# A change to a kernel

A Trainium2 kernel in Tile. Each change is traced through the code before it is run; then its result is given, and at the end why.

## The inputs

From the reference program:

~~~python
kernel_name = 'mk_adj_preln_d4_adj_128_38d3dd'
~~~

The reference program's inputs, by name, type and shape:

~~~text
x: float32 [64, 256, 128]
adj: float32 [256, 256]
L0_gnn_b_lin: float32 [256]
L0_gnn_a: float32 [256]
L1_gnn_Wi: float32 [128, 128]
L1_gnn_bi: float32 [128]
L1_gnn_We: float32 [256, 1]
L1_gnn_be: float32 [1]
L1_gnn_Wn: float32 [256, 128]
L1_gnn_bn: float32 [128]
L1_gnn_Wm: float32 [256, 128]
L1_gnn_bm: float32 [128]
L2_gnn_q: float32 [128, 128]
L2_gnn_k: float32 [128, 128]
L2_gnn_v: float32 [128, 128]
L3_gnn_w3_w: float32 [128, 256]
L3_gnn_w3_b: float32 [128]
L3_gnn_u3_w: float32 [128, 128]
L3_gnn_u3_b: float32 [128]
L3_gnn_w4_w: float32 [128, 256]
L3_gnn_w4_b: float32 [128]
L3_gnn_w5_w: float32 [128, 256]
L3_gnn_w5_b: float32 [128]
L3_gnn_u5_w: float32 [128, 128]
L3_gnn_u5_b: float32 [128]
~~~

## The kernel

This version passes the check below.

~~~python
from contextlib import ExitStack
import concourse.bass as bass
import concourse.tile as tile
from concourse import mybir
from concourse.masks import make_identity
from concourse._compat import with_exitstack
F32 = mybir.dt.float32
AF = mybir.ActivationFunctionType
ALU = mybir.AluOpType
AX = mybir.AxisListType
P = 128
N = 256
NB = 2
W = NB * N
G = 2 * NB
LN_EPS = 1e-5
FLT_MAX = 3.4028234663852886e38
STEPS = 5
INV_SQRT_D = 1.0 / (128.0 ** 0.5)
AFTER_PE = 3
def flat(t):
    return t.rearrange("p a b -> p (a b)")
class Load:
    TILES = {"dve": 1132, "act": 1604, "pool": 1800}
    def __init__(self):
        self.dve = 0.0
        self.act = 0.0
        self.pool = 0.0
    def take(self):
        e = min(self.TILES, key=lambda k: getattr(self, k) + self.TILES[k])
        setattr(self, e, getattr(self, e) + self.TILES[e])
        return e
@with_exitstack
def kernel_body(ctx: ExitStack, tc: tile.TileContext, ins: dict, out: bass.AP):
    nc = tc.nc
    x = ins["x"]
    adj = ins["adj"]
    n_groups = x.shape[0] // NB
    const = ctx.enter_context(tc.tile_pool(name="const", bufs=1))
    ps_a = ctx.enter_context(tc.tile_pool(name="ps_a", bufs=1, space=bass.MemoryType.PSUM))
    ps_b = ctx.enter_context(tc.tile_pool(name="ps_b", bufs=2, space=bass.MemoryType.PSUM))
    ps_h = ctx.enter_context(tc.tile_pool(name="ps_h", bufs=1, space=bass.MemoryType.PSUM))
    ps_s2 = ctx.enter_context(tc.tile_pool(name="ps_s2", bufs=2, space=bass.MemoryType.PSUM))
    ps_e = ctx.enter_context(tc.tile_pool(name="ps_e", bufs=2, space=bass.MemoryType.PSUM))
    def psum(shape, name):
        return ps_b.tile(shape, F32, tag="ps_b", name=name)
    def psum_a(shape, name):
        return ps_a.tile(shape, F32, tag="ps_a", name=name)
    def psum_h(shape, name):
        return ps_h.tile(shape, F32, tag="ps_h", name=name)
    ident = const.tile([P, P], F32, name="ident")
    make_identity(nc, ident)
    ones = const.tile([P, P], F32, name="ones")
    nc.gpsimd.memset(ones, 1.0)
    neg_half = const.tile([P, 2 * NB], F32, name="neg_half")
    nc.gpsimd.memset(neg_half, -0.5)
    def column(name, queue):
        v = ins[name]
        t = const.tile([P, v.shape[0] // P], F32, name="c_" + name)
        queue.dma_start(out=t, in_=v.rearrange("(c p) -> p c", p=P))
        return t
    adj_n = const.tile([P, 2, N], F32, name="adj_n")
    nc.sync.dma_start(out=adj_n, in_=adj.rearrange("(c p) m -> p c m", p=P))
    a_col = column("L0_gnn_a", nc.scalar)
    blin = column("L0_gnn_b_lin", nc.scalar)
    wi = const.tile([P, P], F32, name="wi")
    nc.sync.dma_start(out=wi, in_=ins["L1_gnn_Wi"])
    we = const.tile([P, 2], F32, name="we")
    nc.scalar.dma_start(out=we, in_=ins["L1_gnn_We"].rearrange("(c p) o -> p (c o)", p=P))
    wn1 = const.tile([P, P + 1], F32, name="wn1")
    nc.sync.dma_start(out=wn1[:, 0:P], in_=ins["L1_gnn_Wn"][0:P, :])
    wn2 = const.tile([P, P], F32, name="wn2")
    nc.sync.dma_start(out=wn2, in_=ins["L1_gnn_Wn"][P : 2 * P, :])
    wm = const.tile([P, 2, P], F32, name="wm")
    nc.sync.dma_start(out=wm, in_=ins["L1_gnn_Wm"].rearrange("(c p) o -> p c o", p=P))
    bi = column("L1_gnn_bi", nc.scalar)
    bn = column("L1_gnn_bn", nc.scalar)
    bm_bc = const.tile([P, P], F32, name="bm_bc")
    nc.scalar.dma_start(out=bm_bc, in_=ins["L1_gnn_bm"].partition_broadcast(P))
    be_bc = const.tile([P, 1], F32, name="be_bc")
    nc.scalar.dma_start(out=be_bc, in_=ins["L1_gnn_be"].partition_broadcast(P))
    vw = const.tile([P, P], F32, name="vw")
    nc.sync.dma_start(out=vw, in_=ins["L2_gnn_v"])
    biases = {k: column("L3_gnn_" + k, nc.scalar) for k in ("w3_b", "u3_b", "w4_b", "w5_b", "u5_b")}
    with tc.tile_pool(name="setup", bufs=2) as setup:
        adj_t = const.tile([P, 2, N], F32, name="adj_t")
        t_ps = psum([P, 2, N], "adj_t_ps")
        for mc in range(2):
            for c in range(2):
                nc.tensor.transpose(
                    t_ps[:, mc, bass.ts(c, P)], adj_n[:, c, bass.ts(mc, P)], ident
                )
        nc.vector.tensor_copy(adj_t, t_ps)
        mask_h = const.tile([P, 2, N], F32, name="mask_h")
        zero_h = setup.tile([P, 2, N], F32, name="zero_h")
        nc.vector.tensor_scalar(zero_h, adj_t, 0.0, 0.5 * 0.005, ALU.is_equal, ALU.mult)
        nc.vector.scalar_tensor_tensor(mask_h, adj_t, 0.5, zero_h, ALU.mult, ALU.add)
        a_win = const.tile([P, 2, 63], F32, name="a_win")
        nc.vector.memset(a_win, 0.0)
        a_rep = setup.tile([P, 2, P], F32, name="a_rep")
        nc.vector.memset(a_rep, 0.2)
        for c in range(2):
            nc.vector.tensor_scalar(
                a_win[:, c, 31:32], a_col[:, c : c + 1], 0.8, None, ALU.mult
            )
            nc.vector.tensor_scalar(
                a_rep[:, c, :], a_rep[:, c, :], a_col[:, c : c + 1], None, ALU.mult
            )
        v2_ps = psum([P, P], "v2_ps")
        for c in range(2):
            nc.tensor.matmul(
                v2_ps, lhsT=adj_n[:, c, P : 2 * P], rhs=a_rep[:, c, :],
                start=(c == 0), stop=(c == 1),
            )
        v2_rep = const.tile([P, P], F32, name="v2_rep")
        nc.vector.tensor_copy(v2_rep, v2_ps)
        wt_rep = const.tile([P, P], F32, name="wt_rep")
        nc.vector.memset(wt_rep, 1.0)
        nc.vector.tensor_scalar(wt_rep, wt_rep, we[:, 1:2], None, ALU.mult)
        nc.vector.tensor_copy(wn1[:, P : P + 1], we[:, 0:1])
        be_h = const.tile([P, 1], F32, name="be_h")
        nc.vector.tensor_scalar(be_h, be_bc, 0.5, None, ALU.mult)
        def load_t(name):
            t = setup.tile(list(ins[name].shape), F32, tag="raw", name="raw_" + name, bufs=4)
            nc.sync.dma_start(out=t, in_=ins[name])
            return t
        def transposed(src, name, scale=None):
            tp = psum([P, P], name + "_ps")
            nc.tensor.transpose(tp, src, ident)
            t = const.tile([P, P], F32, name=name)
            if scale is None:
                nc.vector.tensor_copy(t, tp)
            else:
                nc.vector.tensor_scalar(t, tp, scale, None, ALU.mult)
            return t
        q_t = transposed(load_t("L2_gnn_q"), "q_t")
        k_t = transposed(load_t("L2_gnn_k"), "k_t")
        qk_ps = psum([P, P], "qk_ps")
        nc.tensor.matmul(qk_ps, lhsT=q_t, rhs=k_t, start=True, stop=True)
        qk = const.tile([P, P], F32, name="qk")
        nc.vector.tensor_copy(qk, qk_ps)
        ws = {}
        for k in ("w3_w", "w4_w", "w5_w"):
            raw = load_t("L3_gnn_" + k)
            s = setup.tile([P, P], F32, tag="wsum", name="sum_" + k)
            nc.vector.tensor_tensor(s, raw[:, 0:P], raw[:, P : 2 * P], ALU.add)
            ws[k] = transposed(s, "t_" + k)
        u3_t = transposed(load_t("L3_gnn_u3_w"), "u3_t")
        u5_th = transposed(load_t("L3_gnn_u5_w"), "u5_th", 0.5)
        w34_t = const.tile([P, P], F32, name="w34_t")
        nc.vector.tensor_tensor(w34_t, ws["w3_w"], ws["w4_w"], ALU.subtract)
        def bias_sum(a, b, scale, name):
            t = const.tile([P, 1], F32, name=name)
            nc.vector.tensor_tensor(t, biases[a], biases[b], ALU.add)
            if scale != 1.0:
                nc.vector.tensor_scalar(t, t, scale, None, ALU.mult)
            return t
        bz = bias_sum("w3_b", "u3_b", 0.5, "bz")
        br = bias_sum("w4_b", "u3_b", 0.5, "br")
        bh = bias_sum("w5_b", "u5_b", 1.0, "bh")
    rp = ctx.enter_context(tc.tile_pool(name="relu", bufs=8))
    ap = ctx.enter_context(tc.tile_pool(name="act0", bufs=2))
    bp = ctx.enter_context(tc.tile_pool(name="act", bufs=1))
    sp = ctx.enter_context(tc.tile_pool(name="small", bufs=4))
    x_g = x.rearrange("(g b) (c p) f -> g p (b c) f", b=NB, p=P)
    out_g = out.rearrange("(g b) (c p) f -> g p (b c) f", b=NB, p=P)
    load = Load()
    def dve(n, fast=False):
        load.dve += 130 + n * 0.521 if fast else 100 + n * 1.042
        return nc.vector
    def act(n):
        load.act += 190 + n * 0.833
        return nc.scalar
    def ln_relu(pool, xt, tag, ln):
        st = sp.tile([P, G, 6], F32, tag=tag + "_st", name="bst", bufs=2)
        mv = sp.tile([P, G, 2], F32, tag=tag + "_mv", name="bmv", bufs=2)
        for g in range(G):
            dve(P).bn_stats(st[:, g, :], xt[:, g, :])
            if g & 1 or pool is ap:
                yield 1
        for g in range(G):
            dve(6).bn_aggr(mv[:, g, :], st[:, g, :])
        ve = sp.tile([P, G], F32, tag=tag + "_ve", name="bve", bufs=2)
        dve(G).tensor_scalar(ve, mv[:, :, 1], LN_EPS, None, ALU.add)
        h = pool.tile([P, G, P], F32, tag=ln, name=tag, bufs=3 if pool is ap else 1)
        dve(W).tensor_tensor(h, xt, mv[:, :, 0:1].to_broadcast([P, G, P]), ALU.subtract)
        yield 3
        rstd = sp.tile([P, G], F32, tag=tag + "_rs", name="brs", bufs=2)
        load.pool += 1300
        nc.gpsimd.tensor_tensor(rstd, ve, neg_half, ALU.pow)
        yield 2
        dve(W).scalar_tensor_tensor(
            h, h, 0.0, rstd.unsqueeze(2).to_broadcast([P, G, P]), ALU.max, ALU.mult
        )
        yield 1
        return h
    def mm(out, lhsT, rhs, **flags):
        for c in range(4):
            nc.tensor.matmul(
                out[bass.ts(c, 32), :], lhsT=lhsT[:, bass.ts(c, 32)], rhs=rhs, **flags
            )
    def tr(out, src):
        mm(out, lhsT=src, rhs=ident, start=True, stop=True)
    def transpose_blocks(pool, src, tag, space):
        tp = space([P, G, P], tag + "_ps")
        for g in range(G):
            tr(tp[:, g, :], src[:, g, :])
        yield AFTER_PE
        t = pool.tile([P, G, P], F32, tag=tag, name=tag)
        act(W).copy(t, tp)
        yield 1
        return t
    def load_x(g):
        xt = ap.tile([P, G, P], F32, tag="xt", name="xt", bufs=5)
        nc.sync.dma_start(out=xt, in_=x_g[g])
        return xt
    def head(xt, to):
        h = yield from ln_relu(ap, xt, "h0", "h0")
        h_t = yield from transpose_blocks(ap, h, "h0t", psum_h)
        s1 = ap.tile([P, 2, W], F32, tag="s1", name="s1")
        s1n = ap.tile([P, 2, W], F32, tag="s1n", name="s1n")
        for ec in range(2):
            p = psum_h([P, W], "s1_ps")
            mm(
                p, lhsT=adj_t[:, 0, bass.ts(ec, P)], rhs=flat(h_t), start=True, stop=True
            )
            yield AFTER_PE
            dve(W).tensor_scalar(s1[:, ec, :], p, blin[:, ec : ec + 1], None, ALU.add)
            dve(W, True).tensor_scalar(s1n[:, ec, :], s1[:, ec, :], -1.0, None, ALU.mult)
            yield 1
        to.update(h=h, h_t=h_t, s1=s1, s1n=s1n)
    def senders(b, of, to):
        p = ps_s2.tile([P, 2, N], F32, tag="s2_ps", name="s2_ps")
        for ec in range(2):
            mm(
                p[:, ec, :], lhsT=adj_t[:, 1, bass.ts(ec, P)],
                rhs=flat(of["h_t"][:, 2 * b : 2 * b + 2, :]), start=True, stop=True,
            )
        yield AFTER_PE
        s2 = ap.tile([P, 2, N], F32, tag="s2", name="s2")
        act(W).copy(s2, p)
        to.update(s2_ps=p, s2=s2)
        yield 1
    def pairs(b, of, snd, to):
        s1, s1n, h_t, s2, s2_ps = of["s1"], of["s1n"], of["h_t"], snd["s2"], snd["s2_ps"]
        s1n_v = s1n[:, :, bass.ts(b, N)].rearrange("p c (k g t) -> p c g k t", k=2, g=4)
        e_ps = ps_e.tile([P, 2, N], F32, tag="e", name="e_ps")
        mm(flat(e_ps), lhsT=ident, rhs=flat(adj_n), start=True, stop=False)
        for ic in range(2):
            mm(
                e_ps[:, ic, :], lhsT=v2_rep, rhs=flat(h_t[:, 2 * b : 2 * b + 2, :]),
                start=False, stop=False,
            )
        for t in range(32):
            for ec in range(2):
                r = rp.tile([P, 4, 2, N], F32, tag="r", name="r")
                for g2 in range(2):
                    who = load.take()
                    if who == "dve":
                        nc.vector.tensor_tensor(
                            r[:, 2 * g2 : 2 * g2 + 2, :, :],
                            s2_ps[:, ec : ec + 1, :].unsqueeze(1).to_broadcast([P, 2, 2, N]),
                            s1n_v[:, ec, 2 * g2 : 2 * g2 + 2, :, t : t + 1].to_broadcast(
                                [P, 2, 2, N]
                            ),
                            ALU.max,
                        )
                        continue
                    for g in (2 * g2, 2 * g2 + 1):
                        for ic in range(2):
                            i = b * N + ic * P + 32 * g + t
                            if who == "act":
                                nc.scalar.activation(
                                    r[:, g, ic, :], s2[:, ec, :], AF.Relu, bias=s1[:, ec, i : i + 1]
                                )
                            else:
                                nc.gpsimd.tensor_scalar(
                                    r[:, g, ic, :], s2[:, ec, :], FLT_MAX, s1n[:, ec, i : i + 1],
                                    ALU.min, ALU.max,
                                )
                for g in range(4):
                    nc.tensor.matmul(
                        e_ps[bass.ts(g, 32), :, :].rearrange("p a b -> p (a b)"),
                        lhsT=a_win[:, ec, 31 - t : 63 - t], rhs=flat(r[:, g, :, :]),
                        start=False, stop=(t == 31 and ec == 1),
                    )
                yield
        to["e_ps"] = e_ps
    def softmax0(b, of, e_ps, xt, x1):
        h = of["h"]
        nmax = sp.tile([P, 2], F32, tag="nmax", name="nmax")
        dve(W).tensor_reduce(nmax, e_ps, AX.X, ALU.max, negate=True)
        yield 1
        pm = ap.tile([P, 2, N], F32, tag="pm", name="pm")
        rs = sp.tile([P, 2], F32, tag="rs", name="rs")
        for ic in range(2):
            act(N + 60).activation(
                pm[:, ic, :], e_ps[:, ic, :], AF.Exp, bias=nmax[:, ic : ic + 1],
                accum_out=rs[:, ic : ic + 1],
            )
            yield 1
        rh = sp.tile([P, 2], F32, tag="rh", name="rh")
        dve(2).tensor_scalar(rh, rs, 2.0, None, ALU.mult)
        dve(2).reciprocal(rh, rh)
        pt_ps = psum_h([P, 2, N], "pt_ps")
        for jc in range(2):
            for ic in range(2):
                tr(
                    pt_ps[:, jc, bass.ts(ic, P)], pm[:, ic, bass.ts(jc, P)]
                )
        yield AFTER_PE
        pt = ap.tile([P, 2, N], F32, tag="pt", name="pt")
        dve(W).tensor_copy(pt, pt_ps)
        yield 1
        o_ps = psum_h([P, 2, P], "o0_ps")
        sg = ap.tile([P, 2, P], F32, tag="sg", name="sg")
        for ic in range(2):
            for jc in range(2):
                mm(
                    o_ps[:, ic, :], lhsT=pt[:, jc, bass.ts(ic, P)], rhs=h[:, b * 2 + jc, :],
                    start=(jc == 0), stop=(jc == 1),
                )
        yield AFTER_PE
        for ic in range(2):
            act(P).activation(sg[:, ic, :], o_ps[:, ic, :], AF.Tanh, scale=rh[:, ic : ic + 1])
        yield 1
        dve(N, True).tensor_scalar(sg, sg, 0.5, 0.5, ALU.mult, ALU.add)
        dve(N).tensor_tensor(x1[:, bass.ts(b, 2), :], xt[:, bass.ts(b, 2), :], sg, ALU.add)
        yield 1
    def elu(p, bias, tag):
        mn = bp.tile([P, W], F32, tag="elu_m", name="elu_m")
        dve(W).tensor_scalar(mn, p, bias, 0.0, ALU.add, ALU.min)
        yield 1
        rl = bp.tile([P, W], F32, tag="elu_r", name="elu_r")
        act(W).activation(rl, p, AF.Relu, bias=bias)
        ex = bp.tile([P, W], F32, tag="elu_e", name="elu_e")
        act(W).activation(ex, mn, AF.Exp)
        yield 1
        o = bp.tile([P, W], F32, tag=tag, name=tag)
        dve(W).scalar_tensor_tensor(o, ex, -1.0, rl, ALU.add, ALU.add)
        yield 1
        return o
    def layer1(x1):
        h = yield from ln_relu(bp, x1, "h1", "h")
        h_t = yield from transpose_blocks(bp, h, "h_t", psum_a)
        xh_ps = psum_a([P, W], "xh_ps")
        mm(xh_ps, lhsT=wi, rhs=flat(h_t), start=True, stop=True)
        yield AFTER_PE
        xh_t = yield from elu(xh_ps, bi, "xh_t")
        y = bp.tile([P, G, P], F32, tag="y1", name="y1")
        a_src = sp.tile([P, G], F32, tag="a_src", name="a_src")
        for b in range(NB):
            y_ps = psum_a([P, 2, P + 1], "y1_ps")
            for c in range(2):
                mm(
                    y_ps[:, c, :], lhsT=xh_t[:, bass.ts(2 * b + c, P)], rhs=wn1,
                    start=True, stop=True,
                )
            yield AFTER_PE
            dve(2).tensor_scalar(
                a_src[:, bass.ts(b, 2)], y_ps[:, :, P], 0.5, be_h, ALU.mult, ALU.add
            )
            act(N).copy(y[:, bass.ts(b, 2), :], y_ps[:, :, 0:P])
            yield 1
        tgt_ps = psum_a([P, W], "tgt_ps")
        mm(tgt_ps, lhsT=wt_rep, rhs=xh_t, start=True, stop=True)
        x1b = bp.tile([P, G, P], F32, tag="x1b", name="x1b")
        dve(W).tensor_tensor(x1b, x1, bm_bc.unsqueeze(1).to_broadcast([P, G, P]), ALU.add)
        yield AFTER_PE
        ths, e_ts = [], []
        for b in range(NB):
            th = bp.tile([P, 2, N], F32, tag="th", name="th", bufs=2)
            for jc in range(2):
                act(N).activation(
                    th[:, jc, :], tgt_ps[:, bass.ts(b, N)], AF.Tanh,
                    bias=a_src[:, 2 * b + jc : 2 * b + jc + 1], scale=0.5,
                )
            ths.append(th)
        yield 1
        for b in range(NB):
            e_t = bp.tile([P, 2, N], F32, tag="e_t", name="e_t", bufs=2)
            dve(W).scalar_tensor_tensor(e_t, ths[b], 1.0, mask_h, ALU.add, ALU.mult)
            e_ts.append(e_t)
        yield 1
        rsum_ps = psum_a([P, W], "rsum_ps")
        for b in range(NB):
            for jc in range(2):
                mm(
                    rsum_ps[:, bass.ts(b, N)], lhsT=ones, rhs=e_ts[b][:, jc, :],
                    start=(jc == 0), stop=(jc == 1),
                )
        yield AFTER_PE
        self_t = bp.tile([P, W], F32, tag="elu_m", name="self_t")
        dve(W).tensor_tensor(self_t, rsum_ps, xh_t, ALU.mult)
        yield 1
        rc_ps = psum_a([P, W], "rc_ps")
        for b in range(NB):
            for jc in range(2):
                mm(
                    rc_ps[:, bass.ts(b, N)], lhsT=y[:, b * 2 + jc, :], rhs=e_ts[b][:, jc, :],
                    start=(b == 0 and jc == 0), stop=False, skip_group_check=True,
                )
        mm(rc_ps, lhsT=wn2, rhs=self_t, start=False, stop=True, skip_group_check=True)
        yield AFTER_PE
        rc_t = yield from elu(rc_ps, bn, "rc_t")
        o1_ps = psum_a([P, G, P], "o1_ps")
        for g in range(G):
            mm(
                o1_ps[:, g, :], lhsT=rc_t[:, bass.ts(g, P)], rhs=wm[:, 0, :], start=True, stop=False
            )
            mm(
                o1_ps[:, g, :], lhsT=xh_t[:, bass.ts(g, P)], rhs=wm[:, 1, :], start=False, stop=True
            )
        yield AFTER_PE
        x2 = bp.tile([P, G, P], F32, tag="x2", name="x2")
        dve(W).tensor_tensor(x2, o1_ps, x1b, ALU.add)
        yield 1
        return x2
    def layer2(x2):
        h = yield from ln_relu(bp, x2, "h2", "h")
        h_t = yield from transpose_blocks(bp, h, "h_t", psum_a)
        g_ps = psum_a([P, W], "g_ps")
        mm(g_ps, lhsT=qk, rhs=flat(h_t), start=True, stop=True)
        yield AFTER_PE
        g_t = bp.tile([P, W], F32, tag="g_t", name="g_t")
        act(W).copy(g_t, g_ps)
        yield 1
        hv_ps = psum_a([P, G, P], "hv_ps")
        for g in range(G):
            mm(hv_ps[:, g, :], lhsT=h_t[:, g, :], rhs=vw, start=True, stop=True)
        yield AFTER_PE
        hv = bp.tile([P, G, P + 1], F32, tag="hv", name="hv")
        nc.gpsimd.memset(hv[:, :, P : P + 1], 1.0)
        dve(W).tensor_copy(hv[:, :, 0:P], hv_ps)
        yield 1
        x3 = bp.tile([P, G, P], F32, tag="x3", name="x3", bufs=2)
        pms = []
        for b in range(NB):
            s_ps = psum_a([P, 2, N], "s2_ps")
            for mc in range(2):
                mm(
                    s_ps[:, mc, :], lhsT=h_t[:, b * 2 + mc, :], rhs=g_t[:, bass.ts(b, N)],
                    start=True, stop=True,
                )
            yield AFTER_PE
            tn = bp.tile([P, 2, N], F32, tag="th", name="tn", bufs=2)
            act(W).activation(tn, s_ps, AF.Tanh, scale=INV_SQRT_D / 8.0)
            act(W).activation(tn, tn, AF.Exp, scale=8.0)
            yield 1
            pm = bp.tile([P, 2, N], F32, tag="e_t", name="pm2", bufs=2)
            dve(W).tensor_tensor(pm, tn, adj_t, ALU.mult)
            pms.append(pm)
        for b in range(NB):
            o_ps = psum_a([P, 2, P + 1], "o2_ps")
            for c in range(2):
                for mc in range(2):
                    mm(
                        o_ps[:, c, :], lhsT=pms[b][:, mc, bass.ts(c, P)], rhs=hv[:, b * 2 + mc, :],
                        start=(mc == 0), stop=(mc == 1),
                    )
            yield AFTER_PE
            rv = sp.tile([P, 2], F32, tag="rv", name="rv")
            dve(2).reciprocal(rv, o_ps[:, :, P])
            for c in range(2):
                dve(P + 60).scalar_tensor_tensor(
                    x3[:, b * 2 + c, :], o_ps[:, c, 0:P], rv[:, c : c + 1],
                    x2[:, b * 2 + c, :], ALU.mult, ALU.add,
                )
            yield 1
        return x3
    def layer3(x3, hn, h_t):
        hf = flat(h_t)
        for step in range(STEPS):
            m_ps = psum([P, W], "m_ps")
            for b in range(NB):
                for mc in range(2):
                    mm(
                        m_ps[:, bass.ts(b, N)], lhsT=hn[:, b * 2 + mc, :], rhs=adj_t[:, mc, :],
                        start=(mc == 0), stop=(mc == 1),
                    )
            g_ps = psum([P, W], "gate_ps")
            mm(g_ps, lhsT=u3_t, rhs=hf, start=True, stop=False)
            yield AFTER_PE
            m_t = bp.tile([P, W], F32, tag="m_t", name="m_t")
            act(W).copy(m_t, m_ps)
            yield 1
            mm(g_ps, lhsT=ws["w4_w"], rhs=m_t, start=False, stop=True)
            hv_ps = psum([P, W], "hv3_ps")
            mm(hv_ps, lhsT=ws["w5_w"], rhs=m_t, start=True, stop=False)
            yield AFTER_PE
            t_r = bp.tile([P, W], F32, tag="t_r", name="t_r")
            act(W).activation(t_r, g_ps, AF.Tanh, bias=br, scale=0.5)
            yield 1
            rh2 = bp.tile([P, W], F32, tag="rh2", name="rh2")
            dve(W).scalar_tensor_tensor(rh2, t_r, 1.0, hf, ALU.add, ALU.mult)
            yield 1
            mm(
                g_ps, lhsT=w34_t, rhs=m_t, start=False, stop=True, skip_group_check=True
            )
            mm(hv_ps, lhsT=u5_th, rhs=rh2, start=False, stop=True)
            yield AFTER_PE
            t_z = bp.tile([P, W], F32, tag="t_z", name="t_z")
            act(W).activation(t_z, g_ps, AF.Tanh, bias=bz, scale=0.5)
            cand = bp.tile([P, W], F32, tag="cand", name="cand")
            act(W).activation(cand, hv_ps, AF.Tanh, bias=bh)
            yield 1
            df = bp.tile([P, W], F32, tag="df", name="df")
            dve(W).tensor_tensor(df, cand, hf, ALU.subtract)
            zd = bp.tile([P, W], F32, tag="zd", name="zd")
            dve(W).scalar_tensor_tensor(zd, t_z, 1.0, df, ALU.add, ALU.mult)
            hf_new = bp.tile([P, W], F32, tag="hf", name="hf", bufs=2)
            dve(W).scalar_tensor_tensor(hf_new, zd, 0.5, hf, ALU.mult, ALU.add)
            hf = hf_new
            yield 1
            if step < STEPS - 1:
                hn = yield from transpose_blocks(bp, hf.rearrange("p (g n) -> p g n", g=G), "hn", psum)
        tp = psum([P, G, P], "y_ps")
        for g in range(G):
            tr(tp[:, g, :], hf[:, bass.ts(g, P)])
        yield AFTER_PE
        y = bp.tile([P, G, P], F32, tag="y", name="y")
        dve(W).tensor_tensor(y, tp, x3, ALU.add)
        return y
    def first_rest(g, x1):
        x2 = yield from layer1(x1)
        x3 = yield from layer2(x2)
        hn = yield from ln_relu(bp, x3, "h3", "h3")
        h_t = yield from transpose_blocks(bp, hn, "h3t", psum_a)
        chain3.add(last_rest(g, x3, hn, h_t))
    def last_rest(g, x3, hn, h_t):
        y = yield from layer3(x3, hn, h_t)
        nc.sync.dma_start(out=out_g[g], in_=y)
    def drain(piece):
        for _ in piece:
            pass
    class Chain:
        def __init__(self):
            self.queue, self.wait = [], 0
        def add(self, piece):
            self.queue.append(piece)
        def tick(self):
            self.wait -= 1
            while self.queue and self.wait <= 0:
                try:
                    self.wait = next(self.queue[0])
                except StopIteration:
                    self.queue.pop(0)
        def finish(self):
            while self.queue:
                drain(self.queue.pop(0))
            self.wait = 0
    def start(chain, piece):
        chain.add(piece)
        return
        yield
    chain0, chain12, chain3 = Chain(), Chain(), Chain()
    with tc.manual_schedule():
        xts = [load_x(g) for g in range(min(3, n_groups))]
        made, sent = {}, {}
        drain(head(xts[0], made))
        drain(senders(0, made, sent))
        for g in range(n_groups):
            of, made = made, {}
            x1 = ap.tile([P, G, P], F32, tag="x1", name="x1", bufs=3)
            if g + 3 < n_groups:
                xts.append(load_x(g + 3))
            for b in range(NB):
                snd, sent, e = sent, {}, {}
                if b == 0:
                    chain0.add(senders(1, of, sent))
                    if g + 1 < n_groups:
                        chain0.add(head(xts[g + 1], made))
                elif g + 1 < n_groups:
                    chain0.add(senders(0, made, sent))
                for _ in pairs(b, of, snd, e):
                    chain3.tick()
                    chain12.tick()
                    chain0.tick()
                chain0.finish()
                chain0.add(softmax0(b, of, e["e_ps"], xts[g], x1))
            chain0.add(start(chain12, first_rest(g, x1)))
        chain0.finish()
        chain12.finish()
        chain3.finish()
_INS = [
    "x", "adj", "L0_gnn_b_lin", "L0_gnn_a",
    "L1_gnn_Wi", "L1_gnn_bi", "L1_gnn_We", "L1_gnn_be", "L1_gnn_Wn", "L1_gnn_bn", "L1_gnn_Wm", "L1_gnn_bm",
    "L2_gnn_q", "L2_gnn_k", "L2_gnn_v",
    "L3_gnn_w3_w", "L3_gnn_w3_b", "L3_gnn_u3_w", "L3_gnn_u3_b", "L3_gnn_w4_w", "L3_gnn_w4_b",
    "L3_gnn_w5_w", "L3_gnn_w5_b", "L3_gnn_u5_w", "L3_gnn_u5_b",
]
_OUT_SHAPE = (64, 256, 128)
def kernel(**inputs):
    import numpy as _np
    import concourse.bacc as _bacc
    import concourse.tile as _tile
    from concourse import mybir as _mybir
    from concourse.bass_utils import run_bass_kernel_spmd as _run
    nc = _bacc.Bacc("TRN2", target_bir_lowering=False, num_devices=1)
    arrays, args = {}, {}
    for name in _INS:
        a = _np.ascontiguousarray(inputs[name])
        arrays[f"in_{name}_dram"] = a
        args[name] = nc.dram_tensor(
            f"in_{name}_dram", a.shape, _mybir.dt.from_np(a.dtype), kind="ExternalInput"
        ).ap()
    out = nc.dram_tensor("out_0_dram", _OUT_SHAPE, _mybir.dt.float32, kind="ExternalOutput").ap()
    with _tile.TileContext(nc) as tc:
        kernel_body(tc, args, out)
    r = _run(nc, [arrays], core_ids=[0])
    return r.results[0]["out_0_dram"]
~~~

## The check

Each version is built for the chip and then run in the instruction-level simulator with its race detector on. The run must end, and the outputs must be finite and agree with the reference within bounds. A version can fail by a data race, a semaphore race, a deadlock, NaN or inf, wrong values, a read of memory that it has not written, or a refusal by the build. The simulator fills memory that was never written with NaN and refuses most reads of bytes that still belong to an earlier tile. Tile gives a tile its slot at its first write; tiles of one tag take their slots in the order in which the code first writes them, while other ready work may be reordered; a deadlock over slots is found when the kernel is built. The race detector takes semaphore waits and drains, with what follows from them, as order. Queue order serves between TensorE's matmuls and transposes, except in the row-tile case below; on another engine it does not order a compute instruction's write after an earlier compute instruction's read, whatever the distance. It also counts as data races, when nothing orders them, two engines on one PSUM bank and 32-partition quadrant, reads included; two matmuls from different row tiles of one tiling mode into one bank and quadrant; and two Pool instructions in which different Q7 cores both read or both write the same 16 partitions, the cores being counted from each operand's start partition. A wait on an engine's compute instruction covers its earlier compute instructions. Most reads of SBUF or PSUM bytes last written under another tensor's name are refused, padding included.

## Change 1, to the kernel above

~~~diff
--- before.py
+++ after.py
@@ -2,7 +2,7 @@
 import concourse.bass as bass
 import concourse.tile as tile
 from concourse import mybir
-from concourse.masks import make_identity
+from concourse.masks import make_identity, make_upper_triangular
 from concourse._compat import with_exitstack
 F32 = mybir.dt.float32
 AF = mybir.ActivationFunctionType
@@ -18,6 +18,8 @@
 STEPS = 5
 INV_SQRT_D = 1.0 / (128.0 ** 0.5)
 AFTER_PE = 3
+MERGED = {t for t in range(32) if t % 8 in (2, 4, 7)}
+AHEAD = 2
 def flat(t):
     return t.rearrange("p a b -> p (a b)")
 class Load:
@@ -95,14 +97,121 @@
         zero_h = setup.tile([P, 2, N], F32, name="zero_h")
         nc.vector.tensor_scalar(zero_h, adj_t, 0.0, 0.5 * 0.005, ALU.is_equal, ALU.mult)
         nc.vector.scalar_tensor_tensor(mask_h, adj_t, 0.5, zero_h, ALU.mult, ALU.add)
+        def dve_col(name):
+            return setup.tile([P, 2], F32, name=name)
+        sgn = dve_col("sgn")
+        nc.vector.tensor_scalar(sgn, a_col, 0.0, None, ALU.is_ge)
+        tri = setup.tile([P, P], F32, name="tri")
+        make_upper_triangular(nc, tri, 1.0, diag=False)
+        before = psum([P, 4], "before_ps")
+        nc.tensor.matmul(before[:, 0:1], lhsT=tri, rhs=sgn[:, 0:1], start=True, stop=True)
+        nc.tensor.matmul(before[:, 1:2], lhsT=ones, rhs=sgn[:, 0:1], start=True, stop=False)
+        nc.tensor.matmul(before[:, 1:2], lhsT=tri, rhs=sgn[:, 1:2], start=False, stop=True)
+        nc.tensor.matmul(before[:, 2:3], lhsT=ones, rhs=sgn[:, 0:1], start=True, stop=False)
+        nc.tensor.matmul(before[:, 2:3], lhsT=ones, rhs=sgn[:, 1:2], start=False, stop=True)
+        bef = setup.tile([P, 3], F32, name="bef")
+        nc.vector.tensor_copy(bef, before[:, 0:3])
+        n_pos = bef[:, 2:3]
+        places = setup.tile([P, 2, P], F32, name="places")
+        nc.gpsimd.iota(
+            places, pattern=[[1, 2], [2, P]], base=0, channel_multiplier=0,
+            allow_small_or_imprecise_dtypes=True,
+        )
+        e_idx, p_two = dve_col("e_idx"), dve_col("p_two")
+        nc.gpsimd.iota(
+            e_idx, pattern=[[P, 2]], base=0, channel_multiplier=1,
+            allow_small_or_imprecise_dtypes=True,
+        )
+        nc.gpsimd.iota(
+            p_two, pattern=[[1, 2]], base=0, channel_multiplier=2,
+            allow_small_or_imprecise_dtypes=True,
+        )
+        neg_pl, place, dif = dve_col("neg_pl"), dve_col("place"), dve_col("dif")
+        nc.vector.scalar_tensor_tensor(
+            neg_pl, e_idx, n_pos, bef[:, 0:2], ALU.add, ALU.subtract
+        )
+        nc.vector.tensor_tensor(dif, bef[:, 0:2], neg_pl, ALU.subtract)
+        nc.vector.tensor_tensor(dif, dif, sgn, ALU.mult)
+        nc.vector.tensor_tensor(place, dif, neg_pl, ALU.add)
+        a_neg, a_abs, last, a_abs1 = (
+            dve_col("a_neg"), dve_col("a_abs"), dve_col("last"), dve_col("a_abs1"),
+        )
+        nc.vector.tensor_scalar(a_neg, a_col, -1.0, None, ALU.mult)
+        nc.vector.tensor_tensor(a_abs, a_col, a_neg, ALU.max)
+        nc.vector.tensor_scalar(last, place, n_pos, None, ALU.is_equal)
+        nc.vector.tensor_tensor(a_abs1, a_abs, last, ALU.mult)
+        nc.vector.tensor_tensor(a_abs1, a_abs, a_abs1, ALU.subtract)
+        perm = setup.tile([P, 2, 2, P], F32, name="perm")
+        for src in range(2):
+            for c, size in ((0, a_abs), (1, a_abs1)):
+                nc.vector.tensor_scalar(
+                    perm[:, src, c, :], places[:, c, :], place[:, src : src + 1],
+                    size[:, src : src + 1], ALU.is_equal, ALU.mult,
+                )
+        w_p = const.tile([P, 2, N], F32, name="w_p")
+        for half in range(2):
+            p = psum([P, N], "w_p_ps")
+            for src in range(2):
+                nc.tensor.matmul(
+                    p, lhsT=adj_n[:, src, bass.ts(half, P)], rhs=flat(perm[:, src, :, :]),
+                    start=(src == 0), stop=(src == 1),
+                )
+            nc.vector.tensor_copy(w_p[:, half, :], p)
+        blin_p = const.tile([P, 2], F32, name="blin_p")
+        p = psum([P, 2], "blin_ps")
+        for c in range(2):
+            for src in range(2):
+                nc.tensor.matmul(
+                    p[:, c : c + 1], lhsT=perm[:, src, c, :], rhs=blin[:, src : src + 1],
+                    start=(src == 0), stop=(src == 1),
+                )
+        nc.vector.tensor_copy(blin_p, p)
         a_win = const.tile([P, 2, 63], F32, name="a_win")
         nc.vector.memset(a_win, 0.0)
+        for c in range(2):
+            w = a_win[:, c, 31:32]
+            nc.vector.tensor_scalar(w, p_two[:, c : c + 1], n_pos, None, ALU.is_lt)
+            nc.vector.tensor_scalar(w, w, 1.6, -0.8, ALU.mult, ALU.add)
+        odd = setup.tile([P, 1], F32, name="odd")
+        nc.vector.tensor_scalar(odd, p_two[:, 1:2], n_pos, None, ALU.is_equal)
+        p = psum([P, 1], "odd_ps")
+        nc.tensor.matmul(p, lhsT=ones, rhs=odd, start=True, stop=True)
+        odd_all = setup.tile([P, 1], F32, name="odd_all")
+        nc.vector.tensor_copy(odd_all, p)
+        left, left_n, left_b = dve_col("left"), dve_col("left_n"), dve_col("left_b")
+        nc.vector.tensor_tensor(left, a_col, last, ALU.mult)
+        nc.vector.tensor_scalar(left, left, odd_all, 0.8, ALU.mult, ALU.mult)
+        nc.vector.tensor_scalar(left_n, left, -1.0, None, ALU.mult)
+        nc.vector.tensor_tensor(left_b, left_n, blin, ALU.mult)
+        left_rep = setup.tile([P, 2, P], F32, name="left_rep")
+        nc.vector.memset(left_rep, 1.0)
+        for c in range(2):
+            nc.vector.tensor_scalar(
+                left_rep[:, c, :], left_rep[:, c, :], left[:, c : c + 1], None, ALU.mult
+            )
+        left2 = const.tile([P, P], F32, name="left2")
+        p = psum([P, P], "left2_ps")
+        for c in range(2):
+            nc.tensor.matmul(
+                p, lhsT=adj_n[:, c, P : 2 * P], rhs=left_rep[:, c, :],
+                start=(c == 0), stop=(c == 1),
+            )
+        nc.vector.tensor_copy(left2, p)
+        left1 = const.tile([P, 2], F32, name="left1")
+        p = psum([P, 2], "left1_ps")
+        for c in range(2):
+            nc.tensor.matmul(
+                p[:, 0:1], lhsT=adj_n[:, c, 0:P], rhs=left_n[:, c : c + 1],
+                start=(c == 0), stop=(c == 1),
+            )
+        for c in range(2):
+            nc.tensor.matmul(
+                p[:, 1:2], lhsT=ones, rhs=left_b[:, c : c + 1], start=(c == 0), stop=(c == 1)
+            )
+        nc.vector.tensor_copy(left1, p)
         a_rep = setup.tile([P, 2, P], F32, name="a_rep")
         nc.vector.memset(a_rep, 0.2)
         for c in range(2):
-            nc.vector.tensor_scalar(
-                a_win[:, c, 31:32], a_col[:, c : c + 1], 0.8, None, ALU.mult
-            )
             nc.vector.tensor_scalar(
                 a_rep[:, c, :], a_rep[:, c, :], a_col[:, c : c + 1], None, ALU.mult
             )
@@ -161,7 +270,7 @@
     rp = ctx.enter_context(tc.tile_pool(name="relu", bufs=8))
     ap = ctx.enter_context(tc.tile_pool(name="act0", bufs=2))
     bp = ctx.enter_context(tc.tile_pool(name="act", bufs=1))
-    sp = ctx.enter_context(tc.tile_pool(name="small", bufs=4))
+    sp = ctx.enter_context(tc.tile_pool(name="small", bufs=3))
     x_g = x.rearrange("(g b) (c p) f -> g p (b c) f", b=NB, p=P)
     out_g = out.rearrange("(g b) (c p) f -> g p (b c) f", b=NB, p=P)
     load = Load()
@@ -222,10 +331,10 @@
         for ec in range(2):
             p = psum_h([P, W], "s1_ps")
             mm(
-                p, lhsT=adj_t[:, 0, bass.ts(ec, P)], rhs=flat(h_t), start=True, stop=True
+                p, lhsT=w_p[:, 0, bass.ts(ec, P)], rhs=flat(h_t), start=True, stop=True
             )
             yield AFTER_PE
-            dve(W).tensor_scalar(s1[:, ec, :], p, blin[:, ec : ec + 1], None, ALU.add)
+            dve(W).tensor_scalar(s1[:, ec, :], p, blin_p[:, ec : ec + 1], None, ALU.add)
             dve(W, True).tensor_scalar(s1n[:, ec, :], s1[:, ec, :], -1.0, None, ALU.mult)
             yield 1
         to.update(h=h, h_t=h_t, s1=s1, s1n=s1n)
@@ -233,58 +342,96 @@
         p = ps_s2.tile([P, 2, N], F32, tag="s2_ps", name="s2_ps")
         for ec in range(2):
             mm(
-                p[:, ec, :], lhsT=adj_t[:, 1, bass.ts(ec, P)],
+                p[:, ec, :], lhsT=w_p[:, 1, bass.ts(ec, P)],
                 rhs=flat(of["h_t"][:, 2 * b : 2 * b + 2, :]), start=True, stop=True,
             )
         yield AFTER_PE
         s2 = ap.tile([P, 2, N], F32, tag="s2", name="s2")
         act(W).copy(s2, p)
-        to.update(s2_ps=p, s2=s2)
+        yield 1
+        p2 = psum_h([P, N + 2], "left_ps")
+        mm(
+            p2[:, 0:N], lhsT=left2, rhs=flat(of["h_t"][:, 2 * b : 2 * b + 2, :]),
+            start=True, stop=True,
+        )
+        for ic in range(2):
+            mm(
+                p2[:, N + ic : N + ic + 1], lhsT=of["h_t"][:, 2 * b + ic, :], rhs=left1[:, 0:1],
+                start=True, stop=True,
+            )
+        yield AFTER_PE
+        v = sp.tile([P, 2], F32, tag="left_v", name="left_v")
+        dve(2).tensor_scalar(v, p2[:, N : N + 2], left1[:, 1:2], None, ALU.add)
+        adj_l = ap.tile([P, 2, N], F32, tag="adj_l", name="adj_l")
+        for ic in range(2):
+            dve(N).scalar_tensor_tensor(
+                adj_l[:, ic, :], p2[:, 0:N], v[:, ic : ic + 1], adj_n[:, ic, :], ALU.min, ALU.add
+            )
+        to.update(s2_ps=p, s2=s2, adj_l=adj_l)
         yield 1
     def pairs(b, of, snd, to):
         s1, s1n, h_t, s2, s2_ps = of["s1"], of["s1n"], of["h_t"], snd["s2"], snd["s2_ps"]
         s1n_v = s1n[:, :, bass.ts(b, N)].rearrange("p c (k g t) -> p c g k t", k=2, g=4)
         e_ps = ps_e.tile([P, 2, N], F32, tag="e", name="e_ps")
-        mm(flat(e_ps), lhsT=ident, rhs=flat(adj_n), start=True, stop=False)
+        mm(flat(e_ps), lhsT=ident, rhs=flat(snd["adj_l"]), start=True, stop=False)
         for ic in range(2):
             mm(
                 e_ps[:, ic, :], lhsT=v2_rep, rhs=flat(h_t[:, 2 * b : 2 * b + 2, :]),
                 start=False, stop=False,
             )
+        def make(t, ec):
+            r = rp.tile([P, 4, 2, N], F32, tag="r", name="r")
+            for g2 in range(2):
+                who = load.take()
+                if who == "dve":
+                    nc.vector.tensor_tensor(
+                        r[:, 2 * g2 : 2 * g2 + 2, :, :],
+                        s2_ps[:, ec : ec + 1, :].unsqueeze(1).to_broadcast([P, 2, 2, N]),
+                        s1n_v[:, ec, 2 * g2 : 2 * g2 + 2, :, t : t + 1].to_broadcast([P, 2, 2, N]),
+                        ALU.max,
+                    )
+                    continue
+                for g in (2 * g2, 2 * g2 + 1):
+                    for ic in range(2):
+                        i = b * N + ic * P + 32 * g + t
+                        if who == "act":
+                            nc.scalar.activation(
+                                r[:, g, ic, :], s2[:, ec, :], AF.Relu, bias=s1[:, ec, i : i + 1]
+                            )
+                        else:
+                            nc.gpsimd.tensor_scalar(
+                                r[:, g, ic, :], s2[:, ec, :], FLT_MAX, s1n[:, ec, i : i + 1],
+                                ALU.min, ALU.max,
+                            )
+            return r
+        def merge(t, r):
+            for g in range(4):
+                for ic in range(2):
+                    i = b * N + ic * P + 32 * g + t
+                    load.dve += 325
+                    nc.vector.scalar_tensor_tensor(
+                        r[:, g, ic, :], s2_ps[:, 1, :], s1n[:, 1, i : i + 1], r[:, g, ic, :],
+                        ALU.max, ALU.add,
+                    )
+        batches = []
         for t in range(32):
-            for ec in range(2):
-                r = rp.tile([P, 4, 2, N], F32, tag="r", name="r")
-                for g2 in range(2):
-                    who = load.take()
-                    if who == "dve":
-                        nc.vector.tensor_tensor(
-                            r[:, 2 * g2 : 2 * g2 + 2, :, :],
-                            s2_ps[:, ec : ec + 1, :].unsqueeze(1).to_broadcast([P, 2, 2, N]),
-                            s1n_v[:, ec, 2 * g2 : 2 * g2 + 2, :, t : t + 1].to_broadcast(
-                                [P, 2, 2, N]
-                            ),
-                            ALU.max,
-                        )
-                        continue
-                    for g in (2 * g2, 2 * g2 + 1):
-                        for ic in range(2):
-                            i = b * N + ic * P + 32 * g + t
-                            if who == "act":
-                                nc.scalar.activation(
-                                    r[:, g, ic, :], s2[:, ec, :], AF.Relu, bias=s1[:, ec, i : i + 1]
-                                )
-                            else:
-                                nc.gpsimd.tensor_scalar(
-                                    r[:, g, ic, :], s2[:, ec, :], FLT_MAX, s1n[:, ec, i : i + 1],
-                                    ALU.min, ALU.max,
-                                )
-                for g in range(4):
-                    nc.tensor.matmul(
-                        e_ps[bass.ts(g, 32), :, :].rearrange("p a b -> p (a b)"),
-                        lhsT=a_win[:, ec, 31 - t : 63 - t], rhs=flat(r[:, g, :, :]),
-                        start=False, stop=(t == 31 and ec == 1),
-                    )
-                yield
+            batches += [(t, 2)] if t in MERGED else [(t, 0), (t, 1)]
+        early = {}
+        for k, (t, ec) in enumerate(batches):
+            if k + AHEAD < len(batches) and batches[k + AHEAD][1] == 2:
+                early[k + AHEAD] = make(batches[k + AHEAD][0], 0)
+            if ec == 2:
+                r = early.pop(k)
+                merge(t, r)
+            else:
+                r = make(t, ec)
+            for g in range(4):
+                nc.tensor.matmul(
+                    e_ps[bass.ts(g, 32), :, :].rearrange("p a b -> p (a b)"),
+                    lhsT=a_win[:, ec % 2, 31 - t : 63 - t], rhs=flat(r[:, g, :, :]),
+                    start=False, stop=(k == len(batches) - 1),
+                )
+            yield
         to["e_ps"] = e_ps
     def softmax0(b, of, e_ps, xt, x1):
         h = of["h"]
@@ -579,9 +726,10 @@
                 chain0.finish()
                 chain0.add(softmax0(b, of, e["e_ps"], xts[g], x1))
             chain0.add(start(chain12, first_rest(g, x1)))
-        chain0.finish()
-        chain12.finish()
-        chain3.finish()
+        while chain0.queue or chain12.queue or chain3.queue:
+            chain3.tick()
+            chain12.tick()
+            chain0.tick()
 _INS = [
     "x", "adj", "L0_gnn_b_lin", "L0_gnn_a",
     "L1_gnn_Wi", "L1_gnn_bi", "L1_gnn_We", "L1_gnn_be", "L1_gnn_Wn", "L1_gnn_bn", "L1_gnn_Wm", "L1_gnn_bm",
~~~

### Trace

1. The diff, in order.
 - Import of `make_upper_triangular`; constants `MERGED` (t%8 in 2,4,7) and `AHEAD = 2`.
 - Setup: new small tiles in `setup`, PSUM tiles on tag `ps_b`, new const tiles `w_p`, `blin_p`, `left2`, `left1`; `a_win` gets ±0.8.
 - Pool `small` goes from bufs 4 to 3.
 - `head` and `senders` read `w_p` and `blin_p`. `senders` adds `left_ps` (tag `ps_h`), `left_v` and `adj_l`.
 - `pairs` is split into `make` and `merge` over `batches`.
 - The tail ticks the three chains in turn.

2. Tile names. `dve_col` passes distinct names. The passing `column` helper creates many bufs=1 tiles through one variable `t`, kept apart only by name, so naming by `name=` holds. Each `dve_col` tile has its own slots.

3. Order of the channels. `tri` strictly upper as `lhsT` gives out[m] = sum over k<m of sgn[k]. Column 1 of `before` adds the chunk-0 total, and column 2 is the total. Each `start=True` clears the bits of the bank, but the Trainium skill's PSUM page says data stays, and every earlier column is already complete. Column 3 is never copied. `neg_pl` = e + n_pos − before, and `place` takes before for sgn=1. Places are therefore a permutation of 0..255, with positives first.

4. `places[c,q]` = c+2q, so a pair q holds places 2q and 2q+1. With n_pos = 131, q=65 holds place 130 (positive) and 131 (negative). For c=1, `a_abs1` is zero where place == n_pos, so the channel drops out. With n_pos = 130, that place is even and lies in c=0, which uses `a_abs`, so nothing is lost. The weights are +0.8 where 2q+c < n_pos, else −0.8; they agree within each pair except the dropped one, whose s1, s2 and bias are 0 and so contribute 0.

5. `w_p[f,(c q)]` = sum over e of adj[e, half·128+f]·perm[e,c,q]. This is the layout that the old `adj_t[:, half, ts(ec)]` had, permuted and scaled by |a|. `blin_p` follows the same permutation. |a| ≥ 0 moves through relu, so ±0.8·relu(|a|z) = 0.8·a·relu(z).

6. Does the dropped channel return correctly? `left` = 0.8·a·last·odd, where `odd_all` is 1 only if some 2p+1 equals n_pos. As left ≤ 0, left·max(s2,−s1) = min(left·s2, −left·s1). `p2[:,0:N]` is left·s2 on every partition; column N+ic is `left_n`·W1h for row i, and `left1[:,1]` adds `left_n`·blin. The `ALU.min, ALU.add` line forms exactly this plus `adj_n`. The difference from relu is constant over j, which softmax removes. With n_pos even, both sides are 0.

7. New operands. `scalar_tensor_tensor` in `merge` reads one PSUM tensor (`s2_ps`), a pointer scalar `s1n` and `r` in SBUF; in `senders` it reads `p2` in PSUM and `adj_n` in SBUF. The limit of one PSUM tensor input holds. Pool instructions touch SBUF only. `left_ps` is 258·4 = 1032 bytes, inside one bank, and all its columns are written before the two reads. Banks: 1+2+1+2+2 = 8.

8. `ps_h` has one buffer. Could `left_ps` overlap another holder? Its users are `head`, `senders` and `softmax0`, all run by `chain0` or drained before the loop. A generator finishes before the next starts, and within `senders` no other `ps_h` tile is open.

9. `batches`: t=0 and 1 give k=0..3, t=2 is k=4, t=3 is 5 and 6, t=4 is 7. At k=2 the tile for k=4 is made; `merge` at k=4 rewrites it after the full first write. In the middle, k=5 makes the tile for k=7. The last is t=31 (31%8=7), k=51, with `stop=True` and `ec % 2` = 0, so the c=0 window is used. Every merged index is at least 2, so `early.pop` finds its tile. Allocation runs at most two batches ahead with eight slots, so no slot wait reaches a later matmul.

10. Fewer yields: 32·2−12 = 52 per `pairs`, 104 per group instead of 128. Can a chain lag until a tag's slots run out? `first_rest`: `ln_relu` 8, transpose 4, rest of `layer1` 33, `layer2` 36, final ln and transpose 12: 93 ticks. `last_rest`: 5·14 + 4·4 + 3 = 89. Both are below 104.

11. Alignment of the bufs=1 tags `h3` and `h3t`. `chain12` starts near tick 12 of group g+1 and ends near tick 1 of g+2. `chain3` then runs to about tick 91, using `h3` and `h3t` only in step 0. The next `h3` write is at 12+81+2 = 95. `x1` has 3 slots, `x3` has 2, and no backlog accumulates.

12. `chain0` in b=0: softmax 12, senders 8, head 22 = 42 ticks, under 52, and `chain0.finish()` completes it anyway. `adj_l`, `s2` and `s2_ps` with 2 slots hold the current and next b. The `adj_l` read stands at the start of `pairs`.

13. The tail. The old finish ran chain by chain; now the tick order of the loop continues, so step 11's spacing persists: `chain3(30)` ends before `chain12(31)` writes `h3`. The `while` ends when all queues are empty; `start` adds to `chain12` before `chain0` empties.

14. SBUF, 32-byte padding, bytes per partition. const: old 17440, plus `w_p` 2048, `blin_p` 32, `left2` 512, `left1` 32 = 20064. relu: 8·8192 = 65536. act0: 57344 + `adj_l` 4096 = 61440. act: 63520. small: ln tags 1536, six tags·32·3 = 576. Total 212672, against about 208 KiB. It fits, by a few hundred bytes at most. The skill gives the limit only as approximately 208 KiB, so this margin is the weak point. `setup` closes before the main pools open.

15. small at bufs 3: `nmax`, `rs`, `rh`, `left_v`, `rv` and `a_src` each live within one short generator stretch, so three slots suffice.

16. Weighing. Values, slot order and operand rules close. The riskiest new access is `merge` rewriting an early `r`, closed by `r = early.pop(k)` followed by `merge(t, r)` before the matmul, with Tile ordering the cross-engine writes. What remains open is the narrow space margin and the unprinted triangular helper. The forecast is a pass.

Verdict before the run: it passes the check (chance of passing: 84 in 100).

### Result

The version passed the check. It also gave the right result on a Trainium2 chip.

## Why change 1 passed

A near version deadlocked:

~~~text
DeadlockException: Deadlock detected!
Tile h3_75021 (needed by I-75022, InstTensorTensor from kernel.py::295) is waiting for a slot of tag 'h3' (without tag= or offset=, a tile's tag is its name) of pool 'act' (bufs=1); all of that tag's slots are held by h3_74539.
If the tiles on a line above must be live at the same time, raise bufs= for their tag or give some of them another tag.
  line 755, in kernel: with _tile.TileContext(nc) as tc:
~~~

From that version to this one:

~~~diff
--- before.py
+++ after.py
@@ -727,7 +727,8 @@
                 chain0.add(softmax0(b, of, e["e_ps"], xts[g], x1))
             chain0.add(start(chain12, first_rest(g, x1)))
-        chain0.finish()
-        chain12.finish()
-        chain3.finish()
+        while chain0.queue or chain12.queue or chain3.queue:
+            chain3.tick()
+            chain12.tick()
+            chain0.tick()
 _INS = [
     "x", "adj", "L0_gnn_b_lin", "L0_gnn_a",
~~~

The weak place is the end of the kernel. Tag `h3` of pool `act` has one slot. `first_rest(g)` writes it, and the last instructions to read it are the `lhsT=hn[:, b * 2 + mc, :]` matmuls of step 0 in `last_rest(g)`. With each engine's order fixed by `tc.manual_schedule()`, code for group 31 must therefore not write `h3` before those matmuls of group 30 are issued.

A group now has 104 ticks. `first_rest(30)` starts about tick 12 of group 31 and takes 93, so it ends about one tick after the last pair. In the near version `chain12.finish()` then drained the rest of `first_rest(30)` and all of `first_rest(31)`, while `last_rest(30)` waited in `chain3` for `chain3.finish()`. The message fits: `h3_75021`, needed by `I-75022`, waits for the slot held by `h3_74539`. The two versions differ only after the group loop, where `first_rest(31)` is the only piece left to write `h3` anew, so these are groups 31 and 30.

The `while chain0.queue or chain12.queue or chain3.queue:` loop ticks `chain3` first and keeps the spacing. Step 0 of `last_rest(30)` is issued about 80 ticks before `first_rest(31)` writes `h3`.

The old finish was safe in the earlier kernel: with 128 ticks, `first_rest(30)` ended near tick 105, leaving about 23 for a step 0 of 14. The deciding rule comes from the check's text on slots, from the message and from `tc.manual_schedule()`: one slot, first writes in code order, and each engine issuing in the order written, so that the matmuls which free the slot stand behind work that waits for it.

The trace in hindsight. The forecast was right. Steps 10, 11 and 13 decided it: 93 and 89 ticks against 104, the `h3` write near tick 95, and a tail that keeps that spacing. All three counts recompute. Step 13 noted that "The old finish ran chain by chain" but did not follow that order to the deadlock it now causes, and step 16 named `merge` as the riskiest access and left only the space margin and the helper open. The space sum of 212672 bytes recomputes too; the pass settles that it fits. It also settles the unprinted `make_upper_triangular`, on which steps 3 and 16 rested.

To carry over. When a change removes yields from the loop that paces several instruction generators, recount where each one stands when the loop ends. Then check, under `tc.manual_schedule()`, that the final drain does not issue a new write to a single-slot tag before the previous tile's last reader.
